# A change to a kernel

A Trainium2 kernel in raw Bass. Each change is traced through the code before it is run; then its result is given, and at the end why.

## The inputs

From the reference program:

~~~python
kernel_name = 'mk_prb_d1_jaxref_r4_1e4857'
~~~

The reference program's inputs, by name, type and shape:

~~~text
L0_attn_x: float32 [16, 512, 256]
L0_attn_Wk: float32 [256, 256]
L0_attn_bk: float32 [256]
L0_attn_Wq: float32 [256, 256]
L0_attn_bq: float32 [256]
L0_attn_Wv: float32 [256, 256]
L0_attn_bv: float32 [256]
L0_ffn_W_r: float32 [256, 256]
L0_ffn_W_k: float32 [256, 256]
L0_ffn_W_v: float32 [256, 256]
L0_ffn_mu_r: float32 [256]
L0_ffn_mu_k: float32 [256]
~~~

## The kernel

This version passes the check below. Parts that the changes do not touch are left out, as marked.

~~~python
from concourse import mybir
from contextlib import ExitStack
def attention_and_channel_mix_kernel(nc, x, Wk, bk, Wq, bq, Wv, bv, Wr, Wkf, Wvf, mu_r, mu_k, out):
    F32 = mybir.dt.float32
    F32R = mybir.dt.float32r
    ALU = mybir.AluOpType
    ACT = mybir.ActivationFunctionType
    AX = mybir.AxisListType
    B, S, D = x.shape
    P = 128
# ... lines 11 to 16 stand in the diff
    KEEP_WARM = 4
    PROB_AT = {3: 0, 2: 512, 0: 896, 1: 1024}
    PROB_COLS = 1280
    PROB_GROUPS = ((0, 512), (512, 1024), (1024, 1280))
    PROB_TILES = ((3,), (2, 0), (1,))
# ... lines 22 to 47 stand in the diff
        prevk, prevr = sb("prevk", [P, NC, S]), sb("prevr", [P, NC, S])
        mixk, mixr = sb("mixk", [P, NC, S]), sb("mixr", [P, NC, S])
        mixk_hi, mixk_lo = sb("mixk_hi", [P, NC, S], F32R), sb("mixk_lo", [P, NC, S], F32R)
        mixr_hi, mixr_lo = sb("mixr_hi", [P, NC, S], F32R), sb("mixr_lo", [P, NC, S], F32R)
        t_hi, t_lo = sb("t_hi", [P, NC, S], F32R), sb("t_lo", [P, NC, S], F32R)
        v_hi = [sb(f"v_hi{n}", [P, NT, D], F32R) for n in range(2)]
        v_lo = [sb(f"v_lo{n}", [P, NT, D], F32R) for n in range(2)]
        probs = sb("probs", [P, PROB_COLS])
        pT_hi, pT_lo = sb("pT_hi", [P, PROB_COLS], F32R), sb("pT_lo", [P, PROB_COLS], F32R)
# ... lines 57 to 69 stand in the diff
        raw_qk = sb("raw_qk", [P, 2, NC, D])
        raw.update({"q": raw_qk[:, 0, :, :], "k": raw_qk[:, 1, :, :]})
        squares = raw_qk[:, :, :, :].rearrange("p n c o -> p (n c o)").rearrange("p (m e) -> p m e", e=PAIR)
        QKV = {"q": 0, "k": 1, "v": 2}
        rows_qk, rows_v = sb("rows_qk", [2 * NC, P]), sb("rows_v", [NC, P])
        shift = sb("shift", [P, 3, NC])
# ... lines 76 to 82 stand in the diff
        def tile_of(banks, i):
            return psum[:, banks[i // 2], (i % 2) * D:(i % 2 + 1) * D]
        def attn_tile(b, i):
            return psum[:, LAST_ATTN_BANK[i], 0:D] if b == B - 1 else tile_of(ATTN_BANK, i)
        def by_tile(bank):
            return psum[:, bank, :].rearrange("p (t d) -> p t d", d=D)
        def score_tile(i, cols):
            bank, at = SCORES[i]
            return psum[:, bank, at:at + cols]
        def features(ap):
            return ap.rearrange("p (q c) -> p c q", c=NC)
        def f32(ap):
# ... lines 95 to 101 stand in the diff
        bias_ready = sem("bias_ready")
        zeroed, consts_ready = sem("zeroed"), sem("consts_ready")
        stats_ready, mv_ready = sem("stats_ready"), sem("mv_ready")
        var_ready, rstd_ready, shift_x_ready = sem("var_ready"), sem("rstd_ready"), sem("shift_x_ready")
        xn_ready = sem("xn_ready")
        xT_ready = sem("xT_ready")
        squares_moved, xT_made = sem("squares_moved"), sem("xT_made")
        x_hi_ready, x_lo_ready = sem("x_hi_ready"), sem("x_lo_ready")
        prev_ready = sem("prev_ready")
        mixk_ready, mixk_hi_ready, mixk_lo_ready = sem("mixk_ready"), sem("mixk_hi_ready"), sem("mixk_lo_ready")
        mixr_ready, mixr_hi_ready, mixr_lo_ready = sem("mixr_ready"), sem("mixr_hi_ready"), sem("mixr_lo_ready")
        t_ready, t_hi_ready, t_lo_ready = sem("t_ready"), sem("t_hi_ready"), sem("t_lo_ready")
        v_ready, v_hi_ready, v_lo_ready = sem("v_ready"), sem("v_hi_ready"), sem("v_lo_ready")
        masked = sem("masked")
        scores_ready, max_ready, exp_ready = sem("scores_ready"), sem("max_ready"), sem("exp_ready")
        pT_ready, pT_hi_ready, pT_lo_ready = sem("pT_ready"), sem("pT_hi_ready"), sem("pT_lo_ready")
        inv_ready = sem("inv_ready")
        attn_ready, attn_added = sem("attn_ready"), sem("attn_added")
        key_ready, relu_ready = sem("key_ready"), sem("relu_ready")
        act_ready, act_hi_ready, act_lo_ready = sem("act_ready"), sem("act_hi_ready"), sem("act_lo_ready")
        gate_ready, tanh_ready = sem("gate_ready"), sem("tanh_ready")
        ffn_ready, ffn_gated = sem("ffn_ready"), sem("ffn_gated")
        ffn_added = sem("ffn_added")
        y_ready = sem("y_ready")
# ... lines 126 to 134 stand in the diff
            return psum[:, BIAS_BANK, at:at + NC * len(names)].rearrange("p (n o) -> p n o", o=NC)
        def by_chunk(n):
            return psum[:, W_BANK[n], :].rearrange("p (c o) -> p c o", o=D)
        block = ctx.enter_context(nc.Block())
        x_v = x.rearrange("b (t p) d -> b p t d", p=P)
        out_v = out.rearrange("b (t p) d -> b p t d", p=P)
        @block.sync
        def _(sp):
            for h in range(2):
                sp.dma_start(x_all[:, 0, 2 * h:2 * h + 2, :], x_v[0, :, 2 * h:2 * h + 2, :]).then_inc(x0_loaded[h], 16)
            def load_w(n, w_in):
                sp.dma_start(raw[n][:, :, :], w_in.rearrange("(o p) c -> p o c", p=P)).then_inc(w_loaded[n], 16)
            load_w("kf", Wkf)
            load_w("v", Wv)
# ... lines 149 to 155 stand in the diff
                    sp.wait_ge(xT_made, b - BY_SQUARES)
                to = squares[:, :, :].rearrange("p (t a) e -> p a t e", a=NB)
                for a in range(NB):
                    for g in range(NB):
                        sp.dma_start(to[g * SQ:(g + 1) * SQ, a],
                                     xn[a * SQ:(a + 1) * SQ, :, g * PAIR:(g + 1) * PAIR]).then_inc(squares_moved, 16)
            load(1)
            sp.wait_ge(x_loaded[1], 16)
# ... lines 164 to 180 stand in the diff
                for n, ((s_hi, s_lo), (m_hi, m_lo)) in enumerate(parts):
                    nc.tensor.matmul(dst, s_hi, m_hi, start=(n == 0), stop=False)
                    nc.tensor.matmul(dst, s_hi, m_lo, start=False, stop=False)
                    last = nc.tensor.matmul(dst, s_lo, m_hi, start=False, stop=(n == len(parts) - 1))
                return last
            def halves(hi, lo, c, cols):
                return hi[:, c, cols], lo[:, c, cols]
            def transpose_x(b):
                pe.wait_ge(xn_ready, 4 * b + 4)
                if b > 0:
                    pe.wait_ge(mixr_ready, b)
                for c in range(NC):
                    for i in range(NT):
                        last = nc.tensor.transpose(psum[:, XT_BANK[c], i * P:(i + 1) * P],
                                                   features(xn[:, i, :])[:, c], ident[:, :])
                last.then_inc(xT_ready, 1)
            def project_t(b):
# ... lines 198 to 217 stand in the diff
                    if i % 2 == 1:
                        last.then_inc(v_ready, 1)
            def transpose_w(n):
                for c in range(NC):
                    for o in range(NC):
                        last = nc.tensor.transpose(psum[:, W_BANK[n], c * D + o * P:c * D + (o + 1) * P],
                                                   raw[n][:, o, c * P:(c + 1) * P] if n == "vf" else features(raw[n][:, o, :])[:, c],
                                                   ident[:, :])
# ... lines 226 to 232 stand in the diff
                at = NC * QKV[names[0]]
                k = NC * len(names)
                nc.tensor.transpose(psum[:, BIAS_BANK, at:at + k], rows[:, :], ident[0:k, 0:k]).then_inc(bias_ready, 1)
# ... lines 236 to 238 left out
            transpose_bias(("q", "k"), rows_qk)
            pe.wait_ge(w_loaded["kf"], 16)
            transpose_w("kf")
# ... lines 242 to 277 stand in the diff
                            for c in range(NC)])
                    else:
                        for c in range(NC):
                            last = nc.tensor.matmul(score_tile(0, P), x_first[:, c, :], t_first[:, c, :],
                                                    start=(c == 0), stop=(c == NC - 1))
# ... lines 283 to 297 stand in the diff
                            at = PROB_AT[i] + j * P
                            last = nc.tensor.transpose(psum[:, PROB_BANK[g], at % 512:at % 512 + P],
# ... lines 300 to 309 stand in the diff
                    if i % 2 == 1:
# ... lines 311 to 320 stand in the diff
                    if i % 2 == 1:
# ... lines 322 to 346 stand in the diff
            for n, w_in in (("q", Wq), ("k", Wk)):
                sc.dma_start(raw[n][:, :, :], w_in.rearrange("(o p) c -> p o c", p=P)).then_inc(w_loaded[n], 16)
            sc.preload_act_table(ACT.Exp)
            for n in ("q", "k", "v"):
                sc.wait_ge(w_loaded[n], 16)
                for o in range(NC):
                    nc.scalar.activation(scratch[n][:, o, :], raw[n][:, o, :], ACT.Copy,
                                         accum_out=row_total[:, QKV[n], o:o + 1]).then_inc(total_ready, 1)
            def upper_x(b):
                if b < BY_SQUARES:
                    sc.wait_ge(xT_ready, b + 1)
                else:
                    sc.wait_ge(xT_made, b - BY_SQUARES + 1)
            def upper_x_chunk(b, c):
                nc.scalar.activation(x_first[:, c, :], psum[:, XT_BANK[c], 0:P], ACT.Copy, bias=UNIT)
                nc.scalar.activation(x_hi[:, c, :], psum[:, XT_BANK[c], :], ACT.Copy, bias=UNIT).then_inc(x_hi_ready, 1)
            def weigh_previous(b, c):
                sc.wait_ge(mixr_ready, b)
                sc.wait_ge(x_lo_ready, 2 * b + c + 1)
                nc.scalar.activation(prevk[:, c, 1:S], psum[:, XT_BANK[c], 0:S - 1], ACT.Copy, scale=mu_left["k"][:, c:c + 1])
                nc.scalar.activation(prevr[:, c, 1:S], psum[:, XT_BANK[c], 0:S - 1], ACT.Copy,
                                     scale=mu_left["r"][:, c:c + 1]).then_inc(prev_ready, 1)
            def normalise(b, tiles=range(NT)):
                sc.wait_ge(shift_x_ready, b + 1)
                if b > BY_SQUARES:
                    sc.wait_ge(squares_moved, 16 * NB * NB * (b - BY_SQUARES))
# ... lines 373 to 379 stand in the diff
                if b > 0:
                    sc.wait_ge(taken, 2 * b)
                nc.scalar.activation(dst[:, :, :], src[:, :, :], ACT.Copy).then_inc(dst_ready, 1)
            def upper_t(b, chunks=range(NC)):
                for d in chunks:
# ... lines 385 to 392 stand in the diff
                sc.wait_ge(w_ready, W_AT[n])
                nc.scalar.activation(w_hi[n][:, :, :], by_chunk(n), ACT.Copy, scale=W_SCALE[n]).then_inc(w_hi_ready, 1)
            normalise(0, (2, 3))
            upper_w("kf")
            upper_x(0)
            for c in range(NC):
# ... lines 399 to 416 stand in the diff
                                         bias=neg_max[:, i:i + 1], accum_out=row_sum[:, i:i + 1]).then_inc(exp_ready, 1)
            def rectify(b, o):
                sc.wait_ge(key_ready, 2 * b + o + 1)
# ... lines 420 to 455 stand in the diff
                for t in range(NT):
                    if b == 0:
# ... lines 458 to 464 stand in the diff
                for t in range(NT):
                    nc.vector.bn_aggr(mv[:, t, :], stats[:, t, :]).then_inc(mv_ready, 1)
                dv.wait_ge(mv_ready, 4 * b + 4)
                nc.vector.tensor_scalar(neg_mean[:, :], mv[:, :, 0], -1.0, None, ALU.mult)
# ... lines 469 to 475 stand in the diff
                dv.wait_ge(x_hi_ready, 2 * b + c + 1)
                nc.vector.scalar_tensor_tensor(out=x_lo[:, c, :], in0=psum[:, XT_BANK[c], :], scalar=UNIT, in1=f32(x_hi[:, c, :]),
                                               op0=ALU.add, op1=ALU.subtract).then_inc(x_lo_ready, 1)
            def mix(b, c):
                dv.wait_ge(prev_ready, 2 * b + c + 1)
                if b > 0:
                    dv.wait_ge(mixk_lo_ready, b)
                k = nc.vector.scalar_tensor_tensor(out=mixk[:, c, :], in0=psum[:, XT_BANK[c], :], scalar=mu["k"][:, c:c + 1],
                                                   in1=prevk[:, c, :], op0=ALU.mult, op1=ALU.add)
                if b > 0:
                    dv.wait_ge(mixr_lo_ready, b)
                r = nc.vector.scalar_tensor_tensor(out=mixr[:, c, :], in0=psum[:, XT_BANK[c], :], scalar=mu["r"][:, c:c + 1],
                                                   in1=prevr[:, c, :], op0=ALU.mult, op1=ALU.add)
                if c == NC - 1:
                    k.then_inc(mixk_ready, 1)
                    r.then_inc(mixr_ready, 1)
            def lower_t(b, chunks=range(NC)):
                for d in chunks:
                    dv.wait_ge(t_hi_ready, 2 * b + d + 1)
                    nc.vector.tensor_tensor(t_lo[:, d, :], psum[:, T_BANK[d], :], f32(t_hi[:, d, :]),
                                            ALU.subtract).then_inc(t_lo_ready, 1)
# ... lines 497 to 505 left out
            def prepare(names, at):
                these = slice(QKV[names[0]], QKV[names[-1]] + 1)
                dv.wait_ge(total_ready, NC * (QKV[names[-1]] + 1))
                nc.vector.tensor_scalar(neg_mean_w[:, these, :], row_total[:, these, :], -1.0 / D, None, ALU.mult).then_inc(mean_ready, 1)
                dv.wait_ge(bias_ready, at)
                dv.wait_ge(mean_ready, at)
                nc.vector.scalar_tensor_tensor(out=shift[:, these, :], in0=bias_of(names), scalar=UNIT,
                                               in1=neg_mean_w[:, these, :], op0=ALU.mult, op1=ALU.add).then_inc(shift_ready, 1)
                dv.wait_ge(shift_ready, at)
                for n in names:
                    for o in range(NC):
                        nc.vector.tensor_scalar(raw[n][:, o, :], raw[n][:, o, :], shift[:, QKV[n], o:o + 1],
                                                UNIT if n == "q" else 1.0, ALU.add, ALU.mult).then_inc(w_shifted[n], 1)
            statistics(0)
            prepare(("q", "k"), 1)
            dv.wait_ge(rstd_ready, 1)
            for t in range(2):
                nc.vector.tensor_scalar(xn[:, t, :], x_all[:, 0, t, :], mv[:, t, 0:1], rstd[:, t:t + 1],
                                        ALU.subtract, ALU.mult).then_inc(xn_ready, 1)
            prepare(("v",), 2)
            lower_w("kf")
            dv.wait_ge(mu_loaded, 32)
            for n in ("k", "r"):
                nc.vector.tensor_scalar(mu_left[n][:, :], mu[n][:, :], -1.0, 1.0, ALU.mult, ALU.add).then_inc(mu_left_ready, 1)
            for c in range(NC):
# ... lines 531 to 542 stand in the diff
                for n, i in enumerate(SCORE_ORDER):
                    if i > 0:
                        dv.wait_ge(scores_ready, 3 * b + n + 1)
                        bank, at = SCORES[i]
                        diagonal = psum[:, bank, at + i * P:at + (i + (1 if i > 1 else 2)) * P]
                        nc.vector.tensor_tensor(diagonal, diagonal, mask[:, 0:P if i > 1 else 2 * P], ALU.add).then_inc(masked, 1)
                        dv.wait_ge(masked, 3 * b + n + 1)
                    last = nc.vector.tensor_reduce(neg_max[:, i:i + 1], score_tile(i, (i + 1) * P), AX.X, ALU.max,
                                                   negate=True)
                    if i != 1:
                        last.then_inc(max_ready, 1)
# ... lines 554 to 577 stand in the diff
                    if b + 3 < B:
                        statistics(b + 3)
                    lower_t(b + 1)
                    lower_v(b + 1)
                for h in range(2):
# ... lines 583 to 599 stand in the diff
                gp.dma_start(rows, b_in.rearrange("(o p) -> o p", p=P)).then_inc(b_loaded[n], 16)
            gp.memset(probs[:, 0:2 * P], 0.0).then_inc(zeroed, 1)
            load_bias("q", rows_qk[0:NC, :], bq)
            load_bias("k", rows_qk[NC:2 * NC, :], bk)
            gp.memset(neg_half[:, :], -0.5).then_inc(consts_ready, 1)
            gp.memset(prevk[:, :, 0:1], 0.0).then_inc(consts_ready, 1)
            gp.memset(prevr[:, :, 0:1], 0.0).then_inc(consts_ready, 1)
            for tile in (ident, mask):
                gp.memset(tile[:, :], 0.0).then_inc(zeroed, 1)
            gp.wait_ge(zeroed, 3)
# ... lines 610 to 614 left out
            def inverse_deviation(b):
                gp.wait_ge(var_ready, b + 1)
                if b > 1:
                    gp.wait_ge(xn_ready, 4 * b)
                nc.gpsimd.tensor_tensor(rstd[:, :], var_eps[:, :], neg_half[:, :], ALU.pow).then_inc(rstd_ready, 1)
                gp.wait_ge(rstd_ready, b + 1)
                nc.gpsimd.tensor_tensor(shift_x[:, :], neg_mean[:, :], rstd[:, :], ALU.mult).then_inc(shift_x_ready, 1)
            def lower(b, whole, hi, lo, hi_ready, lo_ready):
                gp.wait_ge(hi_ready, b + 1)
                nc.gpsimd.tensor_tensor(lo[:, :, :], whole[:, :, :], f32(hi[:, :, :]), ALU.subtract).then_inc(lo_ready, 1)
            load_bias("v", rows_v[:, :], bv)
            inverse_deviation(0)
            for n, m_in in (("k", mu_k), ("r", mu_r)):
                gp.dma_start(mu[n][:, :], m_in.rearrange("(p c) -> p c", c=NC)).then_inc(mu_loaded, 16)
            gp.wait_ge(xn_ready, 4)
# ... lines 630 to 638 stand in the diff
                        gp.wait_ge(act_lo_ready, 2 * b - 1 + o)
                    nc.gpsimd.tensor_tensor(act[:, o, :], relu[:, o, :], relu[:, o, :], ALU.mult).then_inc(act_ready, 1)
                for o in range(NC):
                    gp.wait_ge(act_ready, 2 * b + o + 1)
# ... lines 643 to 658 stand in the diff
    import numpy as _np
    import concourse.bacc as _bacc
# ... lines 661 to 672 left out
~~~

## The check

Each version is built for the chip and then run in the instruction-level simulator with its race detector on. The run must end, and the outputs must be finite and agree with the reference within bounds. A version can fail by a data race, a semaphore race, a deadlock, NaN or inf, wrong values, a read of memory that it has not written, or a refusal by the build. The simulator fills memory that was never written with NaN and refuses most reads of bytes that still belong to an earlier tile.

## Change 1, to the kernel above

~~~diff
--- before.py
+++ after.py
@@ -11,6 +11,7 @@
     NT = S // P
     NC = D // P
     EPS = 1e-5
+    SLOTS = 12
     UNIT = float(D) ** -0.5
     MASKED = -1e30
     WARM_UP = 9
@@ -22,26 +23,26 @@
     SQ = 32
     NB = P // SQ
     PAIR = NC * SQ
+    KEY_BANK = (0, 1)
+    GATE_BANK = (2, 5)
+    T_BANK = (0, 1)
+    V_BANK = (2, 5)
+    XT_BANK = (3, 4)
+    FFN_BANK = (3, 4)
+    PROB_BANK = (6, 7, 5)
     SCORES = {3: (0, 0), 2: (1, 0), 1: (2, 0), 0: (2, 256)}
     SCORE_ORDER = (3, 2, 1, 0)
-    XT_BANK = (3, 4)
-    BY_SQUARES = 2
-    KEY_BANK = (5, 6)
-    PROB_BANK = (7, 0, 1)
-    GATE_BANK = (2, 5)
-    T_BANK = (6, 7)
-    V_BANK = (1, 2)
-    FFN_BANK = (5, 0)
     ATTN_BANK = (6, 7)
     ATTN_ORDER = (3, 2, 1, 0)
-    LAST_ATTN_BANK = {3: 6, 2: 7, 1: 3, 0: 4}
+    LAST_ATTN_BANK = {3: 6, 2: 7, 1: 0, 0: 1}
+    BY_SQUARES = 2
     ctx = ExitStack()
     with ctx:
         def sb(name, shape, dt=F32):
             return ctx.enter_context(nc.sbuf_tensor(name, shape, dt))
         def sem(name):
             return ctx.enter_context(nc.semaphore(name))
-        x_all = sb("x_all", [P, B, NT, D])
+        x_all = sb("x_all", [P, SLOTS, NT, D])
         xn = sb("xn", [P, NT, D])
         x_hi, x_lo = sb("x_hi", [P, NC, S], F32R), sb("x_lo", [P, NC, S], F32R)
         x_first, t_first = sb("x_first", [P, NC, P]), sb("t_first", [P, NC, P])
@@ -57,13 +58,13 @@
         relu = sb("relu", [P, NC, S])
         act = sb("act", [P, NC, S])
         act_hi, act_lo = sb("act_hi", [P, NC, S], F32R), sb("act_lo", [P, NC, S], F32R)
-        gate = sb("gate", [P, NT, D])
+        gate = [sb(f"gate{n}", [P, NT, D]) for n in range(2)]
         stats = sb("stats", [P, NT, 6])
         mv = sb("mv", [P, NT, 2])
         var_eps, rstd = sb("var_eps", [P, NT]), sb("rstd", [P, NT])
         neg_mean, shift_x = sb("neg_mean", [P, NT]), sb("shift_x", [P, NT])
         neg_half = sb("neg_half", [P, NT])
-        neg_max, row_sum, inv_sum = sb("neg_max", [P, NT]), sb("row_sum", [P, NT]), sb("inv_sum", [P, NT])
+        neg_max, row_sum, inv_sum = sb("neg_max", [P, NT]), sb("row_sum", [P, NT]), sb("inv_sum", [P, 2, NT])
         ident = sb("ident", [P, P])
         mask = sb("mask", [P, 2 * P])
         raw = {n: sb(f"raw_{n}", [P, NC, D]) for n in ("v", "kf", "r", "vf")}
@@ -76,7 +77,7 @@
         row_total, neg_mean_w = sb("row_total", [P, 3, NC]), sb("neg_mean_w", [P, 3, NC])
         mu = {n: sb(f"mu_{n}", [P, NC]) for n in ("r", "k")}
         mu_left = {n: sb(f"mu_left_{n}", [P, NC]) for n in ("r", "k")}
-        scratch = {"q": gate[:, 0:2, :], "k": gate[:, 2:4, :], "v": relu[:, 0, :].rearrange("p (c o) -> p c o", o=D)}
+        scratch = {"q": gate[0][:, 0:2, :], "k": gate[0][:, 2:4, :], "v": relu[:, 0, :].rearrange("p (c o) -> p c o", o=D)}
         w_hi = {n: sb(f"w_hi_{n}", [P, NC, D], F32R) for n in ("m", "v", "kf", "r", "vf")}
         w_lo = {n: sb(f"w_lo_{n}", [P, NC, D], F32R) for n in ("m", "v", "kf", "r", "vf")}
         psum = ctx.enter_context(nc.psum_tensor("psum", [P, 8, 512], F32))
@@ -95,7 +96,7 @@
             return ap.bitcast(F32)
         x_loaded = [sem(f"x_loaded_{b}") for b in range(B)]
         x0_loaded = [sem(f"x0_loaded_{h}") for h in range(2)]
-        y_stored = sem("y_stored")
+        y_stored = [sem(f"y_stored_{b}") for b in range(B)]
         w_loaded = {n: sem(f"w_loaded_{n}") for n in ("q", "k", "v", "kf", "r", "vf")}
         b_loaded = {n: sem(f"b_loaded_{n}") for n in ("q", "k", "v")}
         mu_loaded, mu_left_ready = sem("mu_loaded"), sem("mu_left_ready")
@@ -126,9 +127,9 @@
         total_ready, mean_ready, shift_ready = sem("total_ready"), sem("mean_ready"), sem("shift_ready")
         w_shifted = {n: sem(f"w_shifted_{n}") for n in ("q", "k", "v")}
         w_ready, w_hi_ready, w_lo_ready = sem("w_ready"), sem("w_hi_ready"), sem("w_lo_ready")
-        W_BANK = {"kf": 0, "m": 5, "v": 1, "r": 2, "vf": 0}
+        W_BANK = {"kf": 6, "m": 5, "v": 7, "r": 6, "vf": 7}
         W_AT = {n: i + 1 for i, n in enumerate(W_BANK)}
-        BIAS_BANK = 7
+        BIAS_BANK = 0
         W_SCALE = {"m": 1.0, "v": 1.0, "kf": 1.0, "r": 1.0, "vf": 0.5}
         def bias_of(names):
             at = NC * QKV[names[0]]
@@ -149,7 +150,9 @@
             load_w("r", Wr)
             load_w("vf", Wvf)
             def load(b):
-                sp.dma_start(x_all[:, b, :, :], x_v[b]).then_inc(x_loaded[b], 16)
+                if b >= SLOTS:
+                    sp.wait_ge(y_stored[b - SLOTS], 16)
+                sp.dma_start(x_all[:, b % SLOTS, :, :], x_v[b]).then_inc(x_loaded[b], 16)
             def move_squares(b):
                 sp.wait_ge(xn_ready, 4 * b + 4)
                 if b > BY_SQUARES:
@@ -164,17 +167,20 @@
             load(2)
             sp.wait_ge(x_loaded[2], 16)
             load(3)
-            for b in range(B - 1):
+            for b in range(B):
                 if b + 4 < B:
                     load(b + 4)
+                if b > 0:
+                    sp.wait_ge(y_ready, 2 * b)
+                    sp.dma_start(out_v[b - 1], x_all[:, (b - 1) % SLOTS, :, :]).then_inc(y_stored[b - 1], 16)
                 if b + 2 < B:
                     move_squares(b + 2)
-                sp.wait_ge(y_ready, 2 * b + 2)
-                sp.dma_start(out_v[b], x_all[:, b, :, :]).then_inc(y_stored, 16)
             for n, i in enumerate(ATTN_ORDER):
                 sp.wait_ge(attn_added, 4 * (B - 1) + n + 1)
-                sp.dma_start(out_v[B - 1, :, i, :], x_all[:, B - 1, i, :]).then_inc(y_stored, 16)
-            sp.wait_ge(y_stored, 16 * (B - 1 + NT))
+                sp.dma_start(out_v[B - 1, :, i, :], x_all[:, (B - 1) % SLOTS, i, :]).then_inc(y_stored[B - 1], 16)
+            for b in range(B - 1):
+                sp.wait_ge(y_stored[b], 16)
+            sp.wait_ge(y_stored[B - 1], 16 * NT)
         @block.tensor
         def _(pe):
             def three_passes(dst, parts):
@@ -198,20 +204,14 @@
                 pe.wait_ge(x_lo_ready, 2 * b + 2)
                 if b > 0:
                     pe.wait_ge(relu_ready, 2 * b)
-                    pe.wait_ge(pT_lo_ready, 3 * b - 2)
                 for d in range(NC):
                     three_passes(psum[:, T_BANK[d], :], [
                         (halves(w_hi["m"], w_lo["m"], c, slice(d * P, (d + 1) * P)), halves(x_hi, x_lo, c, slice(0, S)))
                         for c in range(NC)]).then_inc(t_ready, 1)
             def project_v(b):
-                if b > 0:
-                    pe.wait_ge(pT_lo_ready, 3 * b)
                 for i in range(NT):
-                    if i == 2:
-                        if b == 0:
-                            pe.wait_ge(w_lo_ready, W_AT["r"])
-                        else:
-                            pe.wait_ge(tanh_ready, 2 * b - 1)
+                    if i % 2 == 0 and b > 0:
+                        pe.wait_ge(tanh_ready, 2 * b - 1 + i // 2)
                     last = three_passes(tile_of(V_BANK, i), [
                         (halves(x_hi, x_lo, c, slice(i * P, (i + 1) * P)), halves(w_hi["v"], w_lo["v"], c, slice(0, D)))
                         for c in range(NC)])
@@ -226,7 +226,7 @@
                 last.then_inc(w_ready, 1)
             def stay_warm(n):
                 for _ in range(n):
-                    nc.tensor.matmul(psum[:, 6, 0:2 * P], probs[:, 0:P], probs[:, 0:2 * P], start=True, stop=True)
+                    nc.tensor.matmul(psum[:, 1, 0:2 * P], probs[:, 0:P], probs[:, 0:2 * P], start=True, stop=True)
             def transpose_bias(names, rows):
                 for n in names:
                     pe.wait_ge(b_loaded[n], 16)
@@ -242,36 +242,31 @@
             stay_warm(KEEP_WARM)
             pe.wait_ge(w_shifted["q"], 2)
             pe.wait_ge(w_shifted["k"], 2)
-            transpose_bias(("v",), rows_v)
             for c in range(NC):
                 for o in range(NC):
                     last = nc.tensor.matmul(psum[:, W_BANK["m"], c * D:(c + 1) * D], features(raw["k"][:, o, :])[:, c],
                                             features(raw["q"][:, o, :]), start=(o == 0), stop=(o == NC - 1))
                 if c == 0:
                     transpose_x(0)
+                    transpose_bias(("v",), rows_v)
             last.then_inc(w_ready, 1)
             pe.wait_ge(w_shifted["v"], 2)
             transpose_w("v")
             pe.wait_ge(w_loaded["r"], 16)
+            pe.wait_ge(w_lo_ready, W_AT["kf"])
             transpose_w("r")
-            pe.wait_ge(w_loaded["vf"], 16)
-            pe.wait_ge(w_lo_ready, W_AT["kf"])
-            transpose_w("vf")
             pe.wait_ge(w_lo_ready, W_AT["m"])
             pe.wait_ge(shift_ready, 2)
             project_t(0)
             pe.wait_ge(w_lo_ready, W_AT["v"])
+            pe.wait_ge(w_loaded["vf"], 16)
+            transpose_w("vf")
             project_v(0)
             def scores(b):
                 pe.wait_ge(t_lo_ready, 2 * b + 2)
                 for i in SCORE_ORDER:
-                    if i == 3:
-                        if b == 0:
-                            pe.wait_ge(w_lo_ready, W_AT["vf"])
-                        else:
-                            pe.wait_ge(ffn_gated, 2 * b)
-                    elif i > 0:
-                        pe.wait_ge(v_lo_ready, 2 * b + 3 - i)
+                    if i == 1:
+                        pe.wait_ge(v_lo_ready, 2 * b + 1)
                     if i > 0:
                         last = three_passes(score_tile(i, (i + 1) * P), [
                             (halves(x_hi, x_lo, c, slice(i * P, (i + 1) * P)), halves(t_hi, t_lo, c, slice(0, (i + 1) * P)))
@@ -283,15 +278,18 @@
                     if i != 1:
                         last.then_inc(scores_ready, 1)
             def keys(b):
-                if b > 0:
-                    pe.wait_ge(attn_added, 4 * b)
                 pe.wait_ge(mixk_lo_ready, b + 1)
                 for o in range(NC):
+                    pe.wait_ge(exp_ready, 4 * b + o + 1)
                     three_passes(psum[:, KEY_BANK[o], :], [
                         (halves(w_hi["kf"], w_lo["kf"], c, slice(o * P, (o + 1) * P)), halves(mixk_hi, mixk_lo, c, slice(0, S)))
                         for c in range(NC)]).then_inc(key_ready, 1)
             def transpose_probs(b):
                 pe.wait_ge(exp_ready, 4 * b + 4)
+                if b > 0:
+                    pe.wait_ge(attn_added, 4 * b)
+                pe.wait_ge(tanh_ready, 2 * b + 2)
+                pe.wait_ge(v_lo_ready, min(2 * b + 4, 2 * B))
                 for g, tiles in enumerate(PROB_TILES):
                     for i in tiles:
                         for j in range(i + 1):
@@ -300,10 +298,16 @@
                                                        probs[:, at:at + P], ident[:, :])
                     last.then_inc(pT_ready, 1)
             def gates(b):
+                if b == 0:
+                    pe.wait_ge(w_lo_ready, W_AT["r"])
                 pe.wait_ge(mixr_lo_ready, b + 1)
                 for i in range(NT):
-                    if i == 2:
-                        pe.wait_ge(relu_ready, 2 * b + 1)
+                    if i == 0:
+                        pe.wait_ge(exp_ready, 4 * b + 4)
+                    elif i == 2:
+                        pe.wait_ge(v_lo_ready, 2 * b + 2)
+                        if b > 0:
+                            pe.wait_ge(pT_lo_ready, 3 * b)
                     last = three_passes(tile_of(GATE_BANK, i), [
                         (halves(mixr_hi, mixr_lo, c, slice(i * P, (i + 1) * P)), halves(w_hi["r"], w_lo["r"], c, slice(0, D)))
                         for c in range(NC)])
@@ -311,10 +315,12 @@
                         last.then_inc(gate_ready, 1)
             def channel_mix(b):
                 pe.wait_ge(act_lo_ready, 2 * b + 2)
-                pe.wait_ge(tanh_ready, 2 * b + 2)
+                if b == 0:
+                    pe.wait_ge(w_lo_ready, W_AT["vf"])
+                pe.wait_ge(mixr_ready, min(b + 2, B))
+                if b == B - 1:
+                    pe.wait_ge(ffn_gated, 2 * b)
                 for i in range(NT):
-                    if i == 2:
-                        pe.wait_ge(pT_lo_ready, 3 * b + 2)
                     last = three_passes(tile_of(FFN_BANK, i), [
                         (halves(act_hi, act_lo, c, slice(i * P, (i + 1) * P)), halves(w_hi["vf"], w_lo["vf"], c, slice(0, D)))
                         for c in range(NC)])
@@ -322,25 +328,28 @@
                         last.then_inc(ffn_ready, 1)
             def attention(b):
                 pe.wait_ge(pT_lo_ready, 3 * b + 3)
-                pe.wait_ge(t_lo_ready, min(2 * b + 4, 2 * B))
+                pe.wait_ge(v_lo_ready, 2 * b + 2)
                 for n, i in enumerate(ATTN_ORDER):
                     last = three_passes(attn_tile(b, i), [
                         ((pT_hi[:, PROB_AT[i] + j * P:PROB_AT[i] + (j + 1) * P], pT_lo[:, PROB_AT[i] + j * P:PROB_AT[i] + (j + 1) * P]),
                          (v_hi[b % 2][:, j, :], v_lo[b % 2][:, j, :])) for j in range(i + 1)])
                     if n % 2 == 1 or b == B - 1:
                         last.then_inc(attn_ready, 1)
+            scores(0)
+            transpose_x(1)
             for b in range(B):
                 following = b + 1 < B
-                scores(b)
-                if b + 1 < BY_SQUARES:
-                    transpose_x(b + 1)
                 keys(b)
-                transpose_probs(b)
                 gates(b)
                 if following:
                     project_t(b + 1)
                     project_v(b + 1)
-                channel_mix(b)
+                    channel_mix(b)
+                    transpose_probs(b)
+                    scores(b + 1)
+                else:
+                    transpose_probs(b)
+                    channel_mix(b)
                 attention(b)
         @block.scalar
         def _(sc):
@@ -373,7 +382,7 @@
                 elif b > 0:
                     sc.wait_ge(xT_ready, b)
                 for t in tiles:
-                    nc.scalar.activation(xn[:, t, :], x_all[:, b, t, :], ACT.Identity, bias=shift_x[:, t:t + 1],
+                    nc.scalar.activation(xn[:, t, :], x_all[:, b % SLOTS, t, :], ACT.Identity, bias=shift_x[:, t:t + 1],
                                          scale=rstd[:, t:t + 1]).then_inc(xn_ready, 1)
             def upper_mix(b, src, dst, src_ready, dst_ready, taken):
                 sc.wait_ge(src_ready, b + 1)
@@ -385,8 +394,8 @@
                     sc.wait_ge(t_ready, 2 * b + d + 1)
                     nc.scalar.activation(t_first[:, d, :], psum[:, T_BANK[d], 0:P], ACT.Copy)
                     nc.scalar.activation(t_hi[:, d, :], psum[:, T_BANK[d], :], ACT.Copy).then_inc(t_hi_ready, 1)
-            def upper_v(b):
-                for h in range(2):
+            def upper_v(b, halves=range(2)):
+                for h in halves:
                     sc.wait_ge(v_ready, 2 * b + h + 1)
                     nc.scalar.activation(v_hi[b % 2][:, 2 * h:2 * h + 2, :], by_tile(V_BANK[h]), ACT.Copy).then_inc(v_hi_ready, 1)
             def upper_w(n):
@@ -399,18 +408,20 @@
                 upper_x_chunk(0, c)
             upper_w("m")
             upper_w("v")
+            sc.wait_ge(mu_left_ready, 2)
+            for c in range(NC):
+                weigh_previous(0, c)
+            upper_t(0)
             upper_w("r")
-            sc.wait_ge(mu_left_ready, 2)
-            weigh_previous(0, 0)
-            upper_t(0, (0,))
-            weigh_previous(0, 1)
-            upper_t(0, (1,))
             upper_w("vf")
+            upper_v(0, (0,))
+            upper_mix(0, mixk, mixk_hi, mixk_ready, mixk_hi_ready, key_ready)
+            upper_v(0, (1,))
             normalise(1)
-            upper_v(0)
-            upper_mix(0, mixk, mixk_hi, mixk_ready, mixk_hi_ready, key_ready)
             upper_mix(0, mixr, mixr_hi, mixr_ready, mixr_hi_ready, gate_ready)
             def exps(b):
+                if b > 0:
+                    sc.wait_ge(inv_ready, b)
                 for n, i in enumerate(SCORE_ORDER):
                     sc.wait_ge(max_ready, 3 * b + min(n, 2) + 1)
                     nc.scalar.activation(probs[:, PROB_AT[i]:PROB_AT[i] + (i + 1) * P], score_tile(i, (i + 1) * P), ACT.Exp,
@@ -420,36 +431,37 @@
                 if b > 0:
                     sc.wait_ge(act_ready, 2 * b - 1 + o)
                 nc.scalar.activation(relu[:, o, :], psum[:, KEY_BANK[o], :], ACT.Relu).then_inc(relu_ready, 1)
+            exps(0)
             for b in range(B):
                 following = b + 1 < B
-                exps(b)
-                rectify(b, 0)
                 if following:
                     upper_x(b + 1)
-                    upper_x_chunk(b + 1, 0)
-                rectify(b, 1)
-                if following:
-                    upper_x_chunk(b + 1, 1)
-                for g, (lo, hi) in enumerate(PROB_GROUPS):
-                    sc.wait_ge(pT_ready, 3 * b + g + 1)
-                    nc.scalar.activation(pT_hi[:, lo:hi], psum[:, PROB_BANK[g], 0:hi - lo], ACT.Copy).then_inc(pT_hi_ready, 1)
-                    if following and g < NC:
-                        weigh_previous(b + 1, g)
+                    for c in range(NC):
+                        upper_x_chunk(b + 1, c)
+                for c in range(NC):
+                    rectify(b, c)
+                    if following:
+                        weigh_previous(b + 1, c)
                 for o in range(NC):
                     sc.wait_ge(relu_ready, 2 * b + o + 1)
                     nc.scalar.activation(act_hi[:, o, :], relu[:, o, :], ACT.Square).then_inc(act_hi_ready, 1)
-                if b > 0:
-                    sc.wait_ge(y_ready, 2 * b)
+                if b > 1:
+                    sc.wait_ge(y_ready, 2 * b - 2)
                 for h in range(2):
                     sc.wait_ge(gate_ready, 2 * b + h + 1)
-                    nc.scalar.activation(gate[:, 2 * h:2 * h + 2, :], by_tile(GATE_BANK[h]), ACT.Tanh, scale=0.5).then_inc(tanh_ready, 1)
+                    nc.scalar.activation(gate[b % 2][:, 2 * h:2 * h + 2, :], by_tile(GATE_BANK[h]), ACT.Tanh, scale=0.5).then_inc(tanh_ready, 1)
                 if b + 2 < B:
                     normalise(b + 2)
                 if following:
                     upper_t(b + 1)
+                    upper_v(b + 1)
                     upper_mix(b + 1, mixk, mixk_hi, mixk_ready, mixk_hi_ready, key_ready)
                     upper_mix(b + 1, mixr, mixr_hi, mixr_ready, mixr_hi_ready, gate_ready)
-                    upper_v(b + 1)
+                for g, (lo, hi) in enumerate(PROB_GROUPS):
+                    sc.wait_ge(pT_ready, 3 * b + g + 1)
+                    nc.scalar.activation(pT_hi[:, lo:hi], psum[:, PROB_BANK[g], 0:hi - lo], ACT.Copy).then_inc(pT_hi_ready, 1)
+                if following:
+                    exps(b + 1)
         @block.vector
         def _(dv):
             def statistics(b):
@@ -458,7 +470,7 @@
                         dv.wait_ge(x0_loaded[t // 2], 16)
                     elif t == 0:
                         dv.wait_ge(x_loaded[b], 16)
-                    nc.vector.bn_stats(stats[:, t, :], x_all[:, b, t, :]).then_inc(stats_ready, 1)
+                    nc.vector.bn_stats(stats[:, t, :], x_all[:, b % SLOTS, t, :]).then_inc(stats_ready, 1)
                 dv.wait_ge(stats_ready, 4 * b + 4)
                 if b > 0:
                     dv.wait_ge(shift_x_ready, b)
@@ -469,7 +481,7 @@
                 nc.vector.tensor_scalar(var_eps[:, :], mv[:, :, 1], EPS, None, ALU.add).then_inc(var_ready, 1)
             def transpose_squares(b):
                 dv.wait_ge(squares_moved, 16 * NB * NB * (b - BY_SQUARES + 1))
-                dv.wait_ge(prev_ready, 2 * b)
+                dv.wait_ge(ffn_gated, 2 * b - 2)
                 nc.vector.transpose(psum[:, XT_BANK[0]:XT_BANK[1] + 1, :].rearrange("p c (m r) -> p c m r", r=SQ),
                                     squares[:, :, :].rearrange("p m (r c) -> p c m r", c=NC)).then_inc(xT_made, 1)
             def lower_x(b, c):
@@ -531,12 +543,11 @@
                 lower_x(0, c)
             lower_w("m")
             lower_w("v")
+            mix(0, 0)
             statistics(1)
+            mix(0, 1)
+            lower_t(0)
             lower_w("r")
-            mix(0, 0)
-            lower_t(0, (0,))
-            mix(0, 1)
-            lower_t(0, (1,))
             lower_w("vf")
             lower_v(0)
             def maxima(b):
@@ -554,24 +565,23 @@
             def weigh(b):
                 for n, i in enumerate(ATTN_ORDER):
                     dv.wait_ge(attn_ready, 2 * b + (n // 2 if b < B - 1 else n) + 1)
-                    nc.vector.scalar_tensor_tensor(out=x_all[:, b, i, :], in0=attn_tile(b, i), scalar=inv_sum[:, i:i + 1],
-                                                   in1=x_all[:, b, i, :], op0=ALU.mult, op1=ALU.add).then_inc(attn_added, 1)
+                    nc.vector.scalar_tensor_tensor(out=x_all[:, b % SLOTS, i, :], in0=attn_tile(b, i), scalar=inv_sum[:, b % 2, i:i + 1],
+                                                   in1=x_all[:, b % SLOTS, i, :], op0=ALU.mult, op1=ALU.add).then_inc(attn_added, 1)
+            maxima(0)
             for b in range(B):
                 following = b + 1 < B
-                maxima(b)
-                if BY_SQUARES <= b + 1 < B:
-                    transpose_squares(b + 1)
-                dv.wait_ge(exp_ready, 4 * b + 4)
-                nc.vector.reciprocal(inv_sum[:, :], row_sum[:, :]).then_inc(inv_ready, 1)
-                if b == 0:
-                    statistics(2)
                 if following:
                     for c in range(NC):
                         lower_x(b + 1, c)
-                for g, (lo, hi) in enumerate(PROB_GROUPS):
-                    dv.wait_ge(pT_hi_ready, 3 * b + g + 1)
-                    nc.vector.tensor_tensor(pT_lo[:, lo:hi], psum[:, PROB_BANK[g], 0:hi - lo], f32(pT_hi[:, lo:hi]),
-                                            ALU.subtract).then_inc(pT_lo_ready, 1)
+                if b > 0:
+                    dv.wait_ge(inv_ready, b)
+                    weigh(b - 1)
+                dv.wait_ge(exp_ready, 4 * b + 4)
+                if b > 1:
+                    dv.wait_ge(attn_added, 4 * b - 4)
+                nc.vector.reciprocal(inv_sum[:, b % 2, :], row_sum[:, :]).then_inc(inv_ready, 1)
+                if b == 0:
+                    statistics(2)
                 if following:
                     for c in range(NC):
                         mix(b + 1, c)
@@ -583,17 +593,24 @@
                     two = slice(2 * h, 2 * h + 2)
                     dv.wait_ge(tanh_ready, 2 * b + h + 1)
                     dv.wait_ge(ffn_ready, 2 * b + h + 1)
-                    nc.vector.scalar_tensor_tensor(out=gate[:, two, :], in0=gate[:, two, :], scalar=1.0, in1=by_tile(FFN_BANK[h]),
-                                                   op0=ALU.add, op1=ALU.mult).then_inc(ffn_gated, 1)
-                if not following:
-                    for h in range(2):
-                        two = slice(2 * h, 2 * h + 2)
-                        dv.wait_ge(ffn_gated, 2 * b + h + 1)
-                        nc.vector.tensor_tensor(x_all[:, b, two, :], x_all[:, b, two, :], gate[:, two, :],
-                                                ALU.add).then_inc(ffn_added, 1)
-                    dv.wait_ge(ffn_added, 2)
-                dv.wait_ge(inv_ready, b + 1)
-                weigh(b)
+                    nc.vector.scalar_tensor_tensor(out=gate[b % 2][:, two, :], in0=gate[b % 2][:, two, :], scalar=1.0,
+                                                   in1=by_tile(FFN_BANK[h]), op0=ALU.add, op1=ALU.mult).then_inc(ffn_gated, 1)
+                for g, (lo, hi) in enumerate(PROB_GROUPS):
+                    dv.wait_ge(pT_hi_ready, 3 * b + g + 1)
+                    nc.vector.tensor_tensor(pT_lo[:, lo:hi], psum[:, PROB_BANK[g], 0:hi - lo], f32(pT_hi[:, lo:hi]),
+                                            ALU.subtract).then_inc(pT_lo_ready, 1)
+                if following:
+                    maxima(b + 1)
+                if b + 2 < B:
+                    transpose_squares(b + 2)
+            for h in range(2):
+                two = slice(2 * h, 2 * h + 2)
+                dv.wait_ge(ffn_gated, 2 * (B - 1) + h + 1)
+                nc.vector.tensor_tensor(x_all[:, (B - 1) % SLOTS, two, :], x_all[:, (B - 1) % SLOTS, two, :], gate[(B - 1) % 2][:, two, :],
+                                        ALU.add).then_inc(ffn_added, 1)
+            dv.wait_ge(ffn_added, 2)
+            dv.wait_ge(inv_ready, B)
+            weigh(B - 1)
         @block.gpsimd
         def _(gp):
             def load_bias(n, rows, b_in):
@@ -630,9 +647,17 @@
             inverse_deviation(1)
             lower(0, mixk, mixk_hi, mixk_lo, mixk_hi_ready, mixk_lo_ready)
             lower(0, mixr, mixr_hi, mixr_lo, mixr_hi_ready, mixr_lo_ready)
+            def add_mix(b):
+                for n, h in enumerate((1, 0)):
+                    two = slice(2 * h, 2 * h + 2)
+                    gp.wait_ge(attn_added, 4 * b + 2 * n + 2)
+                    gp.wait_ge(ffn_gated, 2 * b + h + 1)
+                    nc.gpsimd.tensor_tensor(x_all[:, b % SLOTS, two, :], x_all[:, b % SLOTS, two, :], gate[b % 2][:, two, :], ALU.add).then_inc(y_ready, 1)
             for b in range(B):
                 if b == 0:
                     inverse_deviation(2)
+                if 0 < b < B - 1:
+                    add_mix(b - 1)
                 for o in range(NC):
                     gp.wait_ge(relu_ready, 2 * b + o + 1)
                     if b > 0:
@@ -643,16 +668,13 @@
                     gp.wait_ge(act_hi_ready, 2 * b + o + 1)
                     nc.gpsimd.tensor_tensor(act_lo[:, o, :], act[:, o, :], f32(act_hi[:, o, :]),
                                             ALU.subtract).then_inc(act_lo_ready, 1)
+                if b == B - 1:
+                    add_mix(b - 1)
                 if b + 3 < B:
                     inverse_deviation(b + 3)
                 if b + 1 < B:
                     lower(b + 1, mixk, mixk_hi, mixk_lo, mixk_hi_ready, mixk_lo_ready)
                     lower(b + 1, mixr, mixr_hi, mixr_lo, mixr_hi_ready, mixr_lo_ready)
-                    for n, h in enumerate((1, 0)):
-                        two = slice(2 * h, 2 * h + 2)
-                        gp.wait_ge(attn_added, 4 * b + 2 * n + 2)
-                        gp.wait_ge(ffn_gated, 2 * b + h + 1)
-                        nc.gpsimd.tensor_tensor(x_all[:, b, two, :], x_all[:, b, two, :], gate[:, two, :], ALU.add).then_inc(y_ready, 1)
 _INS = ["L0_attn_x", "L0_attn_Wk", "L0_attn_bk", "L0_attn_Wq", "L0_attn_bq", "L0_attn_Wv", "L0_attn_bv",
         "L0_ffn_W_r", "L0_ffn_W_k", "L0_ffn_W_v", "L0_ffn_mu_r", "L0_ffn_mu_k"]
 def kernel(**inputs):
~~~

### Trace

Step 1. Hunks in order.
- Constants: SLOTS = 12; banks become KEY/T/SCORES 3 and 2 on 0,1; GATE/V on 2,5; XT/FFN on 3,4; PROB on 6,7,5; ATTN on 6,7; last attention on 6,7,0,1.
- Buffers: `x_all` has 12 slots, `gate` two buffers, `inv_sum` is [P, 2, NT]; `scratch` uses `gate[0]`.
- Semaphores: `y_stored` becomes one per b. W_BANK is kf 6, m 5, v 7, r 6, vf 7; BIAS_BANK is 0.
- SP: loads wait for a slot; the store of b-1 precedes `move_squares(b + 2)`; final waits change.
- PE: waits in `project_t`, `project_v`, scores, keys, `transpose_probs`, gates, `channel_mix` and attention; `stay_warm` uses bank 1; the prologue and loop are reordered, with scores one batch ahead.
- ACT: slot index, `upper_v` halves, prologue order, `exps` one ahead, pT_hi late, tanh into `gate[b % 2]`.
- DVE: `transpose_squares` waits on `ffn_gated`; `weigh(b - 1)` is delayed; pT_lo, maxima and squares move to the loop end; the last adds leave the loop.
- GpSimd: `add_mix(b - 1)`.

Step 2. Space and operands. D = 256 and S = 512 follow from the bank shapes. Listed tiles outside `x_all` come to about 144 KiB, plus 48 KiB for 12 slots: about 192 against 208. The old `x_all` at 4 KiB per batch fitted, so B is about 16 or fewer, and B more semaphores on roughly 70 + B stay below the 256 on the core, of which some are reserved. `inv_sum[:, b % 2, i:i + 1]` is a [P, 1] scalar. `add_mix` touches SBUF only, so GpSimd's lack of PSUM access does not stand in its way.

Step 3. Prologue banks. Could a weight bank be overwritten early? r into 6 waits `w_lo_ready` 1 (kf); vf into 7 waits 3 (v). The increment order kf, m, v, r, vf matches W_AT 1 to 5 in PE, ACT and DVE. `project_t(0)` writes bank 0 after `shift_ready` 2, so both bias reads are over. The v bias enters bank 0 after `w_shifted` q,k, so the DVE read of the q,k bias is over. `project_v(0)` writes bank 5 after `w_lo_ready` 2 (m). `gates(0)` waits 4 and `channel_mix(0)` waits 5, both before `transpose_probs(0)` takes 6 and 7.

Step 4. Prologue progress. DVE `prepare(("v",), 2)` waits `bias_ready` 2, now behind `transpose_x(0)`, which needs `xn_ready` 4. DVE gives two, and ACT `normalise(0, (2, 3))` gives two from `shift_x_ready` 1, which needs only `statistics(0)`. DVE then does kf, lower_x, m, v; ACT weighs both chunks; `mix(0, 0)`, `statistics(1)`, `mix(0, 1)` and `lower_t(0)` follow. `upper_w("vf")` needs `w_ready` 5 after `w_lo_ready` 3, which DVE gives before mix. `upper_v` and the mixes follow. No cycle.

Step 5. Banks 0, 1. Scores(b) 3 and 2, then keys, T(b+1), scores(b+1). `keys` waits `exp_ready` 4b+1 and 4b+2, and each exp follows its maximum. `project_t(b+1)` waits `relu_ready` 2b+2. `scores(b+1)` waits `t_lo_ready` 2b+4, which follows t_hi and t_first. All reads are covered.

Step 6. Banks 2, 5. Bank 2: `gates` i = 0 waits `exp_ready` 4b+4; V(b+1) waits `tanh_ready` 2b+1; score 1 waits `v_lo_ready` 2b+3. Score 0 restarts bank 2 only after score 1 is complete, and maximum 1 waits `scores_ready` 3b+3, so PE is finished there before DVE reads. Bank 5: gates wait `v_lo_ready` 2b+2 and `pT_lo_ready` 3b; V(b+1) waits tanh 2b+2; `transpose_probs` waits `v_lo_ready` 2b+4, capped at 2B for the last batch. Closed.

Step 7. Banks 3, 4. Can X(b+2) destroy FFN(b), or FFN(b) destroy X(b+1)? `channel_mix(b)` waits `mixr_ready` b+2, whose mix follows prev and x_lo. `transpose_squares(b + 2)` waits `ffn_gated` 2b+2, and the mixes before it on DVE saw `prev_ready` 2b+4. For b = 0, `transpose_x(1)` needs only `mixr_ready` 1. The next FFN cannot start before mix(b+2). The last one has no X between it and the FFN before, and therefore waits `ffn_gated` 2(B-1). It holds.

Step 8. Banks 6, 7. `transpose_probs(b)` waits `attn_added` 4b; attention(b) waits `pT_lo_ready` 3b+3. Tiles 3, 2 lie in bank 7 and 1, 0 in bank 6, so weigh reads the finished bank. The last batch puts tiles 1, 0 in banks 0, 1: keys(B-1) there were read by relu, and `act_lo_ready` 2B in the preceding `channel_mix` implies that.

Step 9. SBUF reuse. x_hi(b+1) is written after exps(b), which needs the last score. v_hi[(b+1)%2] waits `v_ready` of project_v(b+1), issued after attention(b-1), and matmuls complete in order by the Trainium skill on TensorE. act_hi(b) follows `key_ready`(b), hence `channel_mix(b-1)`. probs(b+1) follows `pT_ready` 3b+3; pT_hi(b) follows the transposes after attention(b-1). `row_sum` is guarded by `inv_ready` b, `neg_max` by `exp_ready`. mixk_hi(b+1) waits `key_ready` 2b+2, mixr_hi(b+1) waits `gate_ready` 2b+2.

Step 10. Double buffers. tanh(b) overwrites gate of b-2: `y_ready` 2b-2 equals add_mix(0..b-2). At b = 2 that is 2, at b = B-1 it is 2B-4, from GpSimd trip B-2. `inv_sum` half b%2 was last read by weigh(b-2), and `attn_added` 4b-4 is exactly that. The final adds use batch B-1, while `add_mix(B-2)` touches the other gate half and another slot.

Step 11. Slots. load(12) waits `y_stored[0]` 16, whose DMA was issued at SP trip 1, while load(12) is at trip 8. The store waits `y_ready` 2b, after both halves of add_mix(b-1), so earlier statistics, normalise and weigh accesses lie behind it. One DMA per semaphore makes 16 unambiguous; the last batch waits for 64 with four DMAs.

Step 12. Cycles in the steady loop, trip b = 5. DVE lower_x(6) needs ACT upper_x(6), `xT_made` 5, from DVE trip 4, whose squares come from SP trip 4 after `y_ready` 8. That is add_mix(3) on GpSimd trip 4, needing weigh(3) early in DVE trip 4. This goes backwards in time, so no loop. weigh(4) needs attention(4), PE trip 4. GpSimd then makes act(5); PE keys, gates, t, v, mix; ACT tanh(5) waits `y_ready` 8. normalise(7) needs `shift_x_ready` 8 from GpSimd trip 4 and squares moved for 6 from SP trip 4. DVE ffn_gated waits `channel_mix(5)`, which needs act_lo and mix(6), both earlier. pT, maxima(6), exps(6) follow, then attention(5).

Step 13. Ends. Trip 0: `normalise(2)` needs inverse_deviation(2), `var_ready` 3 from `statistics(2)` before the mixes, and `xn_ready` 8 from `normalise(1)`. Last trip: PE transposes probabilities first, then `channel_mix`; ACT copies pT_hi; DVE gates before pT_lo, and the FFN needs nothing from pT. GpSimd delays add_mix(B-2) behind act, whose inputs do not need it; SP waits 2(B-1), the exact total. DVE adds the gate, waits `ffn_added` 2, then weighs, and each store follows its own `attn_added`.

Step 14. Weighing. No fault was found. The riskiest new access is the DVE write of X into banks 3, 4 shared with FFN; `dv.wait_ge(ffn_gated, 2 * b - 2)` and `pe.wait_ge(mixr_ready, min(b + 2, B))` close it. What remains is an overlooked ordering in a large reschedule. The forecast is that it passes.

Verdict before the run: it passes the check (chance of passing: 88 in 100).

### Result

The version passed the check. It also gave the right result on a Trainium2 chip.

## Why change 1 passed

A near version failed with a data race:

~~~text
RaceCondition: Single-core race (core 0)
WRITE(inv_sum) without proper synchronization with prior op READ(inv_sum) which is DVE instruction #103, but this WRITE is only synchronized with DVE instructions through #100.
[cut]
~~~

From that version to this one:

~~~diff
--- before.py
+++ after.py
@@ -65,5 +65,5 @@
         neg_mean, shift_x = sb("neg_mean", [P, NT]), sb("shift_x", [P, NT])
         neg_half = sb("neg_half", [P, NT])
-        neg_max, row_sum, inv_sum = sb("neg_max", [P, NT]), sb("row_sum", [P, NT]), sb("inv_sum", [P, NT])
+        neg_max, row_sum, inv_sum = sb("neg_max", [P, NT]), sb("row_sum", [P, NT]), sb("inv_sum", [P, 2, NT])
         ident = sb("ident", [P, P])
         mask = sb("mask", [P, 2 * P])
@@ -482,4 +482,5 @@
             def transpose_squares(b):
                 dv.wait_ge(squares_moved, 16 * NB * NB * (b - BY_SQUARES + 1))
+                dv.wait_ge(ffn_gated, 2 * b - 2)
                 nc.vector.transpose(psum[:, XT_BANK[0]:XT_BANK[1] + 1, :].rearrange("p c (m r) -> p c m r", r=SQ),
                                     squares[:, :, :].rearrange("p m (r c) -> p c m r", c=NC)).then_inc(xT_made, 1)
@@ -565,5 +566,5 @@
                 for n, i in enumerate(ATTN_ORDER):
                     dv.wait_ge(attn_ready, 2 * b + (n // 2 if b < B - 1 else n) + 1)
-                    nc.vector.scalar_tensor_tensor(out=x_all[:, b % SLOTS, i, :], in0=attn_tile(b, i), scalar=inv_sum[:, i:i + 1],
+                    nc.vector.scalar_tensor_tensor(out=x_all[:, b % SLOTS, i, :], in0=attn_tile(b, i), scalar=inv_sum[:, b % 2, i:i + 1],
                                                    in1=x_all[:, b % SLOTS, i, :], op0=ALU.mult, op1=ALU.add).then_inc(attn_added, 1)
             maxima(0)
@@ -577,5 +578,7 @@
                     weigh(b - 1)
                 dv.wait_ge(exp_ready, 4 * b + 4)
-                nc.vector.reciprocal(inv_sum[:, :], row_sum[:, :]).then_inc(inv_ready, 1)
+                if b > 1:
+                    dv.wait_ge(attn_added, 4 * b - 4)
+                nc.vector.reciprocal(inv_sum[:, b % 2, :], row_sum[:, :]).then_inc(inv_ready, 1)
                 if b == 0:
                     statistics(2)
~~~

The easiest place to break is `inv_sum`. The change moves `weigh(b - 1)` from before `maxima(b)` to just before the reciprocal of batch b, both on the Vector engine. `weigh(b - 1)` reads `inv_sum` as its per-partition scalar, and the reciprocal writes it. The near version had one [P, NT] tile and only `dv.wait_ge(exp_ready, 4 * b + 4)` between them, which says nothing about weigh, since the exps of batch b wait for `maxima(b)` and that now comes before weigh. Its message reports this: the write is ordered through DVE instruction #100, while the read is #103, likely one of the `weigh(0)` instructions, which run in trip b = 1.

Here weigh reads half (b - 1) % 2 and the reciprocal writes half b % 2. That half was last read by `weigh(b - 2)`. Each weigh gives four increments, so `dv.wait_ge(attn_added, 4 * b - 4)` covers batches 0 to b - 2 exactly. At b = 0 and 1 the half has had no reader.

The rule comes from the message: the checker wants a wait or an explicit drain even between a read and a later write on the Vector engine. The Trainium skill's VectorE page measures only the read-after-write case, so harm on a chip from the near version is not run.

The same diff adds `dv.wait_ge(ffn_gated, 2 * b - 2)`, which orders the FFN reads of banks 3 and 4 before the next squares transpose. Its absence alone is not run.

The trace in hindsight. The forecast was right. Step 10 decided it: `attn_added` 4b-4 is exactly the count after weigh(b-2). Step 7 closed the other Vector-engine reuse, with `ffn_gated` 2b+2 for the transpose of batch b + 2. The result settles the doubt left in step 14 about an overlooked ordering for the check, and the chip run gave the right result. Step 14 ranked the banks 3 and 4 reuse as riskiest; the near version's run names `inv_sum`.

To carry over. When a read such as weigh is delayed until just before the next batch's write of the same small tile on one engine, check for a second buffer and for a semaphore wait counted to that buffer's last reader; in this checker, queue order alone did not order the pair.
